# A change to a kernel

A Trainium2 kernel in raw Bass. Each change is traced through the code before it is run; then its result is given, and at the end why.

## The inputs

From the reference program:

~~~python
kernel_name = 'mk_conv_seq_d2_conv_nchw128_6e939a'
~~~

The reference program's inputs, by name, type and shape:

~~~text
x: float32 [4, 128, 64, 64]
L0_conv_ln1_w: float32 [128]
L0_conv_ln1_b: float32 [128]
L0_conv_qkv_w: float32 [384, 128]
L0_conv_proj_w: float32 [128, 128]
L0_conv_proj_b: float32 [128]
L0_conv_ln2_w: float32 [128]
L0_conv_ln2_b: float32 [128]
L0_conv_fc1_w: float32 [256, 128]
L0_conv_fc1_b: float32 [256]
L0_conv_fc2_w: float32 [128, 256]
L0_conv_fc2_b: float32 [128]
L1_conv_conv_w: float32 [128, 128, 3, 3]
L1_conv_conv_b: float32 [128]
L1_conv_gn_w: float32 [128]
L1_conv_gn_b: float32 [128]
L1_conv_in_proj_w: float32 [64, 16]
L1_conv_conv1d_w: float32 [32, 1, 4]
L1_conv_conv1d_b: float32 [32]
L1_conv_x_proj_w: float32 [33, 32]
L1_conv_dt_proj_w: float32 [32, 1]
L1_conv_dt_proj_b: float32 [32]
L1_conv_A_log: float32 [32, 16]
L1_conv_D: float32 [32]
L1_conv_out_proj_w: float32 [16, 32]
~~~

## The kernel

This version passes the check below. Parts that the changes do not touch are left out, as marked.

~~~python
from contextlib import ExitStack
import numpy as np
import concourse.bass as bass
from concourse import mybir
F32 = mybir.dt.float32
F16 = mybir.dt.float16
BF16 = mybir.dt.bfloat16
ALU = mybir.AluOpType
ACT = mybir.ActivationFunctionType
AX = mybir.AxisListType
C = 128
HEADS, HD = 4, 32
SIDE = 64
PAD = SIDE + 2
N = SIDE * SIDE
TC = 512
# ... lines 17 to 23 left out
NB = 8
TILES = 4 * NCH
GROUPS_J = 6
# ... lines 27 to 32 left out
def step_order(u):
    counts = {"R": (3, 2, 2), "first": (1, 1, 1), "last": (3, 2, 0, 3)}
    n = counts["first"][u] if u < 3 else counts["last"][u - 12] if u >= 12 else counts["R"][u % 3]
# ... lines 36 to 41 left out
    before = 2 if n == 3 else 1
# ... lines 43 to 47 left out
RING = ring_order()
# ... lines 49 to 54 left out
def consumed(J, u):
    last = (u + NB) // 3 + 1 if u < NB else GROUPS_J + (u - NB) // 3 + 1
    return J * GROUPS_J + last
START = 1
TWO = 2
L, F, E, ST_N, DCONV = 8, 16, 32, 16, 4
RB = 4
NM = N // TC
SLOTS = 11
FRONT = ("conv", "turn", "x0", "x1", "z0", "z1", "d0", "d1", "c", "u0", "u1")
BACK = ("y0", "y1", "o")
STEPS = range(1, L)
FOLDED = ST_N // 2
# ... lines 68 to 70 left out
WIDTHS = {"mean": 128, "ident": 128, "ones": 32, "wq": 384, "wk": 384, "wv": 128, "proj": 512, "spread": 128, "head_bias": 4,
          "w1": 256, "w2": 256, "vecs": len(VECS), "conv": 9 * 128, "xi": 256, "z": 256, "dt": 128, "bc": 128,
          "out": 64, "D": 128, "group": 128, "A": ST_N, "mask": E}
RAW = {"conv1d": 256, "dt_row": 128}
def build(nc, x_in, consts_in, raw_in, out, B):
    at, pos, raw_at, raw_pos = {}, 0, {}, 0
    for k, width in WIDTHS.items():
        at[k] = pos
# ... lines 79 to 82 left out
    with ExitStack() as ctx:
        sb = lambda name, shape, dt=F32: ctx.enter_context(nc.sbuf_tensor(name, shape, dt))
        sems = lambda names: [ctx.enter_context(nc.semaphore("s_" + name)) for name in names.split()]
# ... lines 86 to 88 left out
        expA = sb("expA", [128, ST_N])
        negA = sb("negA", [128, ST_N, E])
# ... lines 91 to 114 left out
        chi, clo = take([128], F16)[0:4, :], take([128], F16)[0:4, :]
        pcur = take([128])[0:96, :]
        used[0] = at_p
        xc, sq, rstd, z, xln = (take([2, TC]) for _ in range(5))
        lnv = take([TC])
        at_final = used[0]
        used[0] = 0
        xln2, hid = take([N]), take([4, TC])
        xc2, sq2, rstd2 = (take([NCH, TC]) for _ in range(3))
        used[0] = 0
        H = take([SLOTS, RB * ST_N * E])
        xcT, us, dtT = (take([2, L * 128]) for _ in range(3))
        sz = take([4, L * 128])
        dpos, mdt = take([L * 128]), take([L * 128])
        uT, yc, yT = dpos, mdt[:, 0:TC], mdt[:, TC:2 * TC]
        csb = take([2, L * RB * ST_N])
        ucb = take([2, 2 * 128])
        ymc, ymT = take([L * 128]), take([L * 128])
        prod, cb = take([2, RB * ST_N]), take([2 * RB])
        gs, gsums = take([8]), take([NM])
        used[0] = 0
        raw = take([raw_pos])
        used[0] = at_final
        fin = take([N])
        xr = x
        ps = ctx.enter_context(nc.psum_tensor("ps", [128, 8, TC], F32))
        w = lambda k: cst[:, at[k]:at[k] + WIDTHS[k]]
        vec = lambda k: cst[:, at["vecs"] + VECS.index(k):at["vecs"] + VECS.index(k) + 1]
        s_cst, s_raw, s_x0, s_x, s_out = sems("cst raw x0 x out")
        s_prep, s_fill = sems("prep fill")
        s_mean, s_xc, s_sq, s_var, s_ln, s_rstd, s_z, s_xln = sems("mean xc sq var ln rstd z xln")
        s_qk, s_q1, s_q2, s_v, s_v1 = sems("qk q1 q2 v v1")
        s_sm, s_red, s_cneg, s_ct, s_chi, s_clo, s_cdma = sems("sm red cneg ct chi clo cdma")
        s_st, s_p32, s_pair, s_acc, s_pv, s_oev = sems("st p32 pair acc pv oev")
        s_lns, s_rcp, s_bc, s_on, s_pcur, s_proj = sems("lns rcp bc on pcur proj")
        s_fc1, s_gelu, s_fc2, s_x2 = sems("fc1 gelu fc2 x2")
        s_fw, s_fr, s_bw, s_br = sems("fw fr bw br")
# ... lines 152 to 157 stand in the diff
        ST, OB = 0, 6
        RB3 = (4, 5, 7)
        FC1, FC2 = 2, 6
        MEAN4, VAR4 = 0, 4
        YB, BB = 4, 5
        BANK = {"conv": 6, "turn": 7, "x0": 6, "x1": 7, "z0": 6, "z1": 7, "d0": 6, "d1": 7, "c": 6, "y0": 7,
                "u0": 6, "u1": 7, "y1": 6, "o": 7}
        GB = 7
        block = ctx.enter_context(nc.Block())
        ds = bass.ds
        def front_read(M, what):
            return TWO + M * len(FRONT) + FRONT.index(what) + 1
        def back_read(M, what):
# ... lines 171 to 176 stand in the diff
            return H[:, slot(t, par), 1024 * pair:1024 * pair + 1024]
        def rows_n_e(ap):
            return ap.rearrange("p (r n e) -> p r n e", r=2, n=ST_N)
        def decay(pair):
            return ps[:, 2 * pair:2 * pair + 2, :].rearrange("p a b -> p (a b)")
        def over_e(ap, t, pair):
            ap = ap[:, 64 * t + 32 * pair:64 * t + 32 * pair + 32].rearrange("p (r n) -> p r n", r=2)
            return ap.unsqueeze(3).broadcast_to([128, 2, ST_N, E])
        def over_n(ap, t, pair):
            ap = ap[:, 128 * t + 64 * pair:128 * t + 64 * pair + 64].rearrange("p (r e) -> p r e", r=2)
            return ap.unsqueeze(2).broadcast_to([128, 2, ST_N, E])
        def ends(ap):
            return ap.rearrange("p (t x) -> p t x", t=L)[:, 0:L:L - 1, :]
        def v_psum():
            return ps[:, VB, :].rearrange("p (k h d) -> p k h d", k=4, h=HEADS)
        def v_rows(i):
            v = vst[:, :].rearrange("p (h k m) -> p k h m", h=HEADS, k=KB)
            return v[:, ds(i * 4, 4), :, :]
        def v_block(h, k):
            return vst[:, (h * KB + k) * HD:(h * KB + k) * HD + HD]
        def head_base(j):
            return (j & (NJ - NCH)) * TC
        def chunks(eng, body):
            with eng.Fori(0, NCH // 2 - 1) as t:
                body(2 * t, 0, True)
                body(2 * t + 1, 1, True)
            body(NCH - 2, 0, True)
            body(NCH - 1, 1, False)
        def mblocks(eng, body):
            body(0, 0, True, False)
            with eng.Fori(0, (NM - 2) // 2) as t:
                body(2 * t + 1, 1, False, False)
                body(2 * t + 2, 0, False, False)
            body(NM - 1, 1, False, True)
        def qchunks(eng, body):
            body(0, True, True, True)
            with eng.Fori(0, NJ - 3) as t:
# ... lines 214 to 229 left out
        def _(pe):
# ... lines 231 to 247 left out
            pe.sem_inc(s_pv, GROUPS_J)
            for q in (s_proj, s_fc2):
                pe.sem_inc(q, START)
            pe.sem_inc(s_sum, 3)
            pe.sem_inc(s_bw, len(BACK))
            pe.sem_inc(s_fc2, TWO - START)
            with pe.Fori(0, B) as b:
# ... lines 255 to 258 left out
                def qkv(i, par, more):
# ... lines 260 to 269 left out
                    for t in range(4):
                        mm = nc.tensor.matmul(ps[:, VB, 128 * t:128 * t + 128], xln[:, par, 128 * t:128 * t + 128],
                                              w("wv"), start=True, stop=True)
                    mm.then_inc(s_v, 1)
                chunks(pe, qkv)
                def max_tile(j, m, head, bank, free):
                    pe.wait_ge(s_red, free)
                    nc.tensor.matmul(ps[:, bank, :], qst[0:96, ds(j * TC + m // NCH * 128, 128)],
                                     kst[0:96, ds(head + m % NCH * TC, TC)],
                                     start=True, stop=True).then_inc(s_sm, 1)
                def scores(j, u, head):
# ... lines 281 to 284 left out
                    for t in range(2):
                        mm = nc.tensor.matmul(ps[:, ST + 2 * (u % 2) + t, :],
                                              kst[0:98, ds(head + (2 * u + t) * 128, 128)],
                                              qst[0:98, ds(j * TC, TC)], start=True, stop=True)
                    mm.then_inc(s_st, 1)
                def pv_round(j, h, r):
# ... lines 291 to 301 left out
                    mm = nc.tensor.matmul(ps[96:128, OB, :], w("ones"), acc[:, g % 2, TC * (r % 2):TC * (r % 2) + TC],
                                          start=(r == 0), stop=tail)
                    if r % 2 == 1 or tail:
                        mm.then_inc(s_pv, 1)
                def turn_max(J, bank, free):
                    pe.wait_ge(s_cneg, J + 1)
                    pe.wait_ge(s_red, free)
                    nc.tensor.transpose(ps[0:4, bank, 0:128], cneg[:, :], w("ident")).then_inc(s_ct, 1)
                def spread_sums(J, bank, free):
                    pe.wait_ge(s_rcp, J + 1)
                    pe.wait_ge(s_red, free)
                    nc.tensor.matmul(ps[0:96, bank, :], w("spread")[96:128, 0:96], rcp[96:128, :],
                                     start=True, stop=True).then_inc(s_bc, 1)
                def out_project(J, bank, free):
# ... lines 316 to 318 left out
                    nc.tensor.matmul(ps[:, bank, :], pcur[:, :], onrm[:, :],
# ... lines 320 to 325 left out
                for m in range(TILES):
                    at = TILES + 2 + m
                    max_tile(1, m, 0, RB3[at % 3], b * RING_IMAGE + at + 1)
# ... lines 329 to 383 left out
                def mlp(i, par, more):
# ... lines 385 to 389 left out
                    for n in range(2):
                        mm = nc.tensor.matmul(ps[:, FC2, :], w("w2")[:, 128 * n:128 * n + 128],
                                              hid[:, 2 * par + n, :], start=(n == 0), stop=(n == 1))
                    mm.then_inc(s_fc2, 1)
                chunks(pe, mlp)
                M0 = b * NM
                def conv(S, lo, hi):
                    M = M0 + S
# ... lines 398 to 400 left out
                    for n in range(lo, hi):
                        rows = x2[:, ds(8 * S + n // 3, 8), n % 3:n % 3 + SIDE]
                        mm = nc.tensor.matmul(ps[:, BANK["conv"], :].rearrange("p (r w) -> p r w", r=8),
                                              w("conv")[:, 128 * n:128 * n + 128], rows,
                                              start=(n == 0), stop=(n == 8))
                    if hi == 9:
                        mm.then_inc(s_fw, 1)
                def turn(S):
                    M = M0 + S
                    pe.wait_ge(s_fr, front_read(M, "conv"))
                    pe.wait_ge(s_br, back_read(M - 3, "o"))
                    for r in range(RB):
                        mm = nc.tensor.transpose(ps[:, BANK["turn"], 128 * r:128 * r + 128],
                                                 yc[:, 128 * r:128 * r + 128], w("ident"))
                    mm.then_inc(s_fw, 1)
                def xi_half(S, n):
                    pe.wait_ge(s_fr, front_read(M0 + S, "turn"))
                    for t in range(4 * n, 4 * n + 4):
                        for r in range(RB):
                            mm = nc.tensor.matmul(ps[32 * r:32 * r + 32, BANK[f"x{n}"], 128 * (t % 4):128 * (t % 4) + 128],
                                                  w("xi")[:, 32 * t:32 * t + 32], yT[:, 128 * r:128 * r + 128],
                                                  start=True, stop=True)
                    mm.then_inc(s_fw, 1)
                def z_pair(S, n):
                    pe.wait_ge(s_fr, front_read(M0 + S, f"x{n}"))
                    for r in range(2):
                        rows = ps[:, BANK[f"z{n}"], :].rearrange("p (t r e) -> p t r e", t=L, r=2)[:, :, r, :]
                        mm = nc.tensor.matmul(rows, yT[:, 256 * n + 128 * r:256 * n + 128 * r + 128],
                                              w("z").rearrange("p (t e) -> p t e", t=L), start=True, stop=True)
                    mm.then_inc(s_fw, 1)
                def dt_half(S, par, n):
                    pe.wait_ge(s_fr, front_read(M0 + S, f"z{n}"))
                    nc.tensor.matmul(ps[:, BANK[f"d{n}"], :], w("dt"), xcT[:, par, TC * n:TC * n + TC],
                                     start=True, stop=True).then_inc(s_fw, 1)
                def bc_columns(S, par, bank, lo):
                    some = w("bc").rearrange("p (r k) -> p r k", r=RB)[:, :, lo:lo + ST_N]
                    for t in range(L):
                        mm = nc.tensor.matmul(ps[:, bank, 64 * t:64 * t + 64].rearrange("p (r n) -> p r n", r=RB),
                                              xcT[:, par, 128 * t:128 * t + 128], some, start=True, stop=True)
                    return mm
                def c_columns(S, par):
                    pe.wait_ge(s_fr, front_read(M0 + S, "d0"))
                    bc_columns(S, par, BANK["c"], ST_N).then_inc(s_fw, 1)
                def b_columns(S, par):
                    pe.wait_ge(s_dbx, START + (M0 + S) * 14)
                    bc_columns(S, par, BB, 0).then_inc(s_b, 1)
                def turn_u(S, n):
                    M = M0 + S
                    if n == 0:
                        pe.wait_ge(s_u, M + 1)
                        pe.wait_ge(s_fr, front_read(M, "c"))
                    else:
                        pe.wait_ge(s_br, back_read(M - 2, "y0"))
                    for t in range(4):
                        at = TC * n + 128 * t
                        mm = nc.tensor.transpose(ps[:, BANK[f"u{n}"], 128 * t:128 * t + 128], uT[:, at:at + 128], w("ident"))
                    mm.then_inc(s_fw, 1)
                def decay_rates(S, par, t):
                    M = M0 + S
                    if t == 1:
                        pe.wait_ge(s_dt, START + M + 1)
                        pe.wait_ge(s_mul, START + M * 14)
                    else:
                        pe.wait_ge(s_add, M * 12 + 2 * (t - 1))
                    for r in range(RB):
                        mm = nc.tensor.matmul(ps[:, r, :], dtT[32 * r:32 * r + 32, par, 128 * t:128 * t + 128],
                                              negA[32 * r:32 * r + 32, :, :].rearrange("p n e -> p (n e)"),
# ... lines 468 to 484 stand in the diff
                    if lo == 0:
                        pe.wait_ge(s_fold, 7 * M + (7 if 7 in ts else 3))
                    runs = [(slot(ts[0], par), ts)]
                    if len(ts) == 4 and par:
                        runs = [(slot(4, par), ts[:2]), (slot(6, par), ts[2:])]
                    for n in range(lo, hi):
                        for at, some in runs:
                            k = len(some)
                            of = H[:, at:at + k, :].rearrange("p s (q n e) -> p s q n e", q=RB, n=ST_N)[:, :, :, n, :]
                            to = ps[:, YB, 128 * (some[0] % 4):128 * (some[0] % 4) + 128 * k]
                            mm = nc.tensor.matmul(to.rearrange("p (s q e) -> p s q e", s=k, q=RB), w("ident"), of,
                                                  start=False,
                                                  stop=(n == FOLDED - 1 and ts != (2, 3) and some is runs[-1][1]))
                    if hi == FOLDED:
                        mm.then_inc(s_sum, 1)
                def sum_23(S, par, lo, hi):
                    sum_states(S, (2, 3), par, lo, hi)
                def sum_1(S, par):
# ... lines 503 to 508 stand in the diff
                    if has_front:
                        pe.wait_ge(s_fr, front_read(M + 2, "u0" if n else "d1"))
                    pe.wait_ge(s_br, back_read(M - 1, "o"))
                    for t in range(4):
                        at = TC * n + 128 * t
                        mm = nc.tensor.transpose(ps[:, BANK[f"y{n}"], 128 * t:128 * t + 128], ymc[:, at:at + 128], w("ident"))
                    mm.then_inc(s_bw, 1)
                def out_project(S, has_front):
                    M = M0 + S
                    pe.wait_ge(s_br, back_read(M, "y1"))
                    if has_front:
                        pe.wait_ge(s_fr, front_read(M + 2, "u1"))
                    rows = ps[:, BANK["o"], :].rearrange("p (r t f) -> p r t f", r=RB, t=L)
                    for t in range(L):
                        mm = nc.tensor.matmul(rows[:, :, t, :], ymT[:, 128 * t:128 * t + 128],
                                              w("out").rearrange("p (r f) -> p r f", r=RB), start=True, stop=True)
                    mm.then_inc(s_bw, 1)
                pe.wait_ge(s_x2, START + (b + 1) * NCH)
                conv(0, 0, 9)
                turn(0)
                for n in range(2):
                    xi_half(0, n)
                for n in range(2):
                    z_pair(0, n)
                for n in range(2):
                    dt_half(0, 0, n)
                c_columns(0, 0)
                b_columns(0, 0)
                for n in range(2):
                    turn_u(0, n)
                decay_rates(0, 0, 1)
                def scan_block(S, par, first, last):
                    other = 1 - par
                    decay_rates(S, par, 2)
                    if not last:
                        conv(S + 1, 0, 6)
                    decay_rates(S, par, 3)
                    if not last:
                        conv(S + 1, 6, 9)
                    if not first:
                        direct(S - 1, other, 1)
                        sum_4567(S - 1, other, 0, 1)
                    if not last:
                        turn(S + 1)
                    decay_rates(S, par, 4)
                    if not first:
                        sum_4567(S - 1, other, 1, 2)
                    if not last:
                        for n in range(2):
                            xi_half(S + 1, n)
                        for n in range(2):
                            z_pair(S + 1, n)
                    if not first:
                        sum_4567(S - 1, other, 2, 3)
                    decay_rates(S, par, 5)
                    if not last:
                        for n in range(2):
                            dt_half(S + 1, other, n)
                    if not first:
                        sum_4567(S - 1, other, 3, FOLDED)
                    decay_rates(S, par, 6)
                    if not last:
                        c_columns(S + 1, other)
                    if not first:
                        turn_y(S - 1, 0, not last)
                    direct(S, par, 0)
                    sum_23(S, par, 0, 2)
                    decay_rates(S, par, 7)
                    if not last:
                        for n in range(2):
                            turn_u(S + 1, n)
                        b_columns(S + 1, other)
                        decay_rates(S + 1, other, 1)
                    sum_23(S, par, 2, 4)
                    if not first:
                        turn_y(S - 1, 1, not last)
                    sum_23(S, par, 4, FOLDED)
                    sum_1(S, par)
# ... lines 587 to 595 stand in the diff
                nc.tensor.matmul(ps[:, GB, 0:NM], w("group"), gsums[:, :], start=True, stop=True).then_inc(s_gmm, 1)
                pe.wait_ge(s_gsq, b + 1)
                nc.tensor.matmul(ps[:, GB, 0:1], w("group"), gs[:, 2:3], start=True, stop=True).then_inc(s_gvv, 1)
        @block.scalar
        def _(act):
            def square(par, L):
                act.wait_ge(s_xc, START + L + 1)
                nc.scalar.activation(sq[:, par, :], xc[:, par, :], ACT.Square).then_inc(s_sq, 1)
            def inverse_deviation(par, L):
                act.wait_ge(s_var, L + 1)
                nc.scalar.activation(lnv[:, :], ps[:, VAR, :], ACT.Ln, bias=vec("eps")).then_inc(s_ln, 1)
                act.wait_ge(s_ln, START + L + 1)
                nc.scalar.activation(rstd[:, par, :], lnv[:, :], ACT.Exp, scale=-0.5).then_inc(s_rstd, 1)
            act.wait_ge(s_cst, 16)
            for q in (s_ln, s_oev, s_gelu, s_v1):
                act.sem_inc(q, START)
            act.sem_inc(s_gelu, 2)
            act.sem_inc(s_fr, TWO)
            act.sem_inc(s_br, TWO + 2 * len(BACK))
            nc.scalar.activation(expA[:, :], w("A"), ACT.Exp).then_inc(s_prep, 1)
            act.wait_ge(s_prep, 5)
            with act.Fori(0, B) as b:
                L0 = b * 2 * NCH
                nc.scalar.preload_act_table_set("natural_log_exp_and_others")
                square(0, L0)
                inverse_deviation(0, L0)
                def qkv(i, par, more):
                    L = L0 + i
                    K = (b * NCH + i) * 2 * HEADS
                    if more:
                        square(1 - par, L + 1)
                    for k in range(2 * HEADS):
                        if k == HEADS and more:
                            inverse_deviation(1 - par, L + 1)
                        act.wait_ge(s_qk, K + k + 1)
                        st = qst if k < HEADS else kst
                        h = k % HEADS
                        nc.scalar.activation(st[0:96, ds(i * TC + h * N, TC)], ps[0:96, QK + h, :],
# ... lines 634 to 686 left out
                M0 = b * NM
                def front(S, what):
                    act.wait_ge(s_fw, (M0 + S) * len(FRONT) + FRONT.index(what) + 1)
                    return ps[:, BANK[what], :]
                def conv_rows(S):
                    act.wait_ge(s_dt, START + M0 + S)
# ... lines 693 to 695 left out
                def silus(S, par):
# ... lines 697 to 699 left out
                    if not (isinstance(S, int) and S < 4):
                        act.wait_ge(s_gate, 2 * (M0 + S) - 3)
                    for n in range(2):
                        to = gates_of(S).rearrange("p (t x) -> p t x", t=L)[:, :, 64 * n:64 * n + 64]
                        nc.scalar.activation(to, front(S, f"z{n}").rearrange("p (t x) -> p t x", t=L),
                                             ACT.Silu).then_inc(s_fr, 1)
                    nc.scalar.preload_act_table_set("natural_log_exp_and_others")
                def dt_parts(S):
                    for n in range(2):
                        half = slice(TC * n, TC * n + TC)
                        bank = front(S, f"d{n}")
                        nc.scalar.activation(mdt[:, half], bank, ACT.Abs, bias=vec("dt_b")).then_inc(s_m, 1)
                        nc.scalar.activation(dpos[:, half], bank, ACT.Relu, bias=vec("dt_b")).then_inc(s_fr, 1)
                def soft_dt(S):
                    M = M0 + S
# ... lines 715 to 718 left out
                def c_rows(S, par):
                    act.wait_ge(s_hc, 14 * (M0 + S) + 1)
                    nc.scalar.activation(csb[:, par, :], front(S, "c"), ACT.Copy).then_inc(s_fr, 1)
# ... lines 722 to 724 left out
                def decays(S, t):
                    for pair in range(2):
                        act.wait_ge(s_da, (M0 + S) * 14 + 2 * (t - 1) + pair + 1)
                        nc.scalar.activation(decay(pair), decay(pair), ACT.Exp).then_inc(s_ex, 1)
                def back(S, what):
                    act.wait_ge(s_bw, len(BACK) + (M0 + S) * len(BACK) + BACK.index(what) + 1)
# ... lines 731 to 744 left out
                def scan_block(S, par, first, last):
# ... lines 746 to 748 left out
                    if not last:
# ... lines 750 to 752 left out
                    if not last:
                        silus(S + 1, other)
                    decays(S, 5)
                    if not last:
# ... lines 757 to 759 left out
                    if not last:
# ... lines 761 to 764 left out
                    if not last:
                        u_rows(S + 1, other)
                    if not last:
# ... lines 768 to 772 left out
                gated_rows(NM - 1, 0)
                gated_rows(NM - 1, 1)
                out_rows(NM - 1)
                nc.scalar.preload_act_table_set("natural_log_exp_and_others")
                act.wait_ge(s_br, back_read(M0 + NM - 1, "o"))
# ... lines 778 to 789 left out
        def _(dve):
# ... lines 791 to 794 left out
            def normalise(par, L):
                dve.wait_ge(s_rstd, L + 1)
                nc.vector.tensor_tensor(z[:, par, :], xc[:, par, :], rstd[:, par, :], ALU.mult).then_inc(s_z, 1)
            dve.sem_inc(s_q2, 4)
            dve.sem_inc(s_red, RING_START)
            for q in (s_xc, s_on, s_x2, s_mul, s_dbx):
                dve.sem_inc(q, START)
            dve.sem_inc(s_gate, 3)
# ... lines 803 to 806 left out
            nc.vector.tensor_tensor(w("xi"), w("xi"), r("conv1d"), ALU.mult).then_inc(s_prep, 1)
            nc.vector.tensor_tensor(w("dt"), w("dt"), r("dt_row"), ALU.mult).then_inc(s_prep, 1)
            dve.wait_ge(s_prep, 4)
            nc.vector.tensor_tensor(negA[:, :, :], expA[:, :].unsqueeze(2).broadcast_to([128, ST_N, E]),
                                    w("mask").unsqueeze(1).broadcast_to([128, ST_N, E]), ALU.mult).then_inc(s_prep, 1)
            dve.wait_ge(s_prep, 5)
            with dve.Fori(0, B) as b:
# ... lines 814 to 816 left out
                def qkv(i, par, more):
                    L = L0 + i
# ... lines 819 to 821 left out
                    for k in range(2 * HEADS):
# ... lines 823 to 828 left out
                        nc.vector.scalar_tensor_tensor(out=low, in0=ps[r:r + 32, QK + h, :], scalar=QS, in1=low,
                                                       op0=ALU.mult, op1=ALU.subtract).then_inc(s_q2, 1)
                chunks(dve, qkv)
                def reduce_tile(j, m, bank):
                    T = (b * NJ + j) * TILES + m
                    dve.wait_ge(s_sm, T + 1)
                    nc.vector.tensor_reduce(mx[:, m:m + 1], ps[:, bank, :], AX.X,
# ... lines 836 to 840 left out
                def max_rows(J, bank, first=False):
# ... lines 842 to 844 left out
                    turned = ps[0:4, bank, 0:128]
                    nc.vector.tensor_scalar(chi[:, :], turned, 1.0 / ROW, None, ALU.mult).then_inc(s_chi, 1)
                    dve.wait_ge(s_chi, J + 1)
                    nc.vector.scalar_tensor_tensor(out=clo[:, :], in0=turned, scalar=1.0 / ROW, in1=chi[:, :],
                                                   op0=ALU.mult, op1=ALU.subtract).then_inc(s_clo, 1)
                    dve.wait_ge(s_clo, J + 1)
                    dve.sem_inc(s_red, 2)
                def scale_sums(J, bank):
                    dve.wait_ge(s_bc, J + 1)
                    nc.vector.tensor_tensor(onrm[:, :], osb[0:96, :], ps[0:96, bank, :],
                                            ALU.mult).then_inc(s_on, 1)
                    dve.wait_ge(s_on, START + J + 1)
                    dve.sem_inc(s_red, 1)
                def add_heads(j, J, bank):
                    dve.wait_ge(s_proj, START + J + 1)
                    xs = x[:, ds((j & (NCH - 1)) * TC, TC)]
                    nc.vector.scalar_tensor_tensor(out=xs, in0=ps[:, bank, :], scalar=w("head_bias")[:, ds(j // NCH, 1)], in1=xs,
                                                   op0=ALU.add, op1=ALU.add).then_inc(s_red, 1)
                def not_used(j, real):
                    dve.wait_ge(s_red, RING_START + b * RING_IMAGE + RING_FIRST + j * len(RING) + sum(real))
                    dve.sem_inc(s_red, len(RING) - sum(real))
# ... lines 866 to 872 left out
                def attend(j, first, has_next, has_max):
                    J = b * NJ + j
                    real = ring_real(first, has_next, has_max)
                    bank = lambda what: RB3[RING.index(what) % 3]
# ... lines 877 to 879 left out
                    for u in range(UNITS):
                        for m in step_order(u):
                            if has_max and not isinstance(m, str):
                                reduce_tile(j + 2, m, bank(m))
                        if u == 1 and has_next:
                            max_rows(J + 1, bank("turn"))
                        if u == 8 and not first:
                            scale_sums(J - 1, bank("spread"))
                        if u == 11 and not first:
                            add_heads(j - 1, J - 1, bank("project"))
# ... lines 890 to 895 left out
                dve.sem_inc(s_red, 1)
# ... lines 897 to 903 left out
                for i in range(NCH):
# ... lines 905 to 908 left out
                    nc.vector.tensor_tensor(xc2[:, i, :], xc2[:, i, :], rstd2[:, i, :], ALU.mult).then_inc(s_z, 1)
                def mlp(i, par, more):
                    G = b * NCH + i
                    dve.wait_ge(s_fc2, TWO + G + 1)
                    nc.vector.scalar_tensor_tensor(
# ... lines 914 to 916 left out
                        op0=ALU.add, op1=ALU.add).then_inc(s_x2, 1)
                chunks(dve, mlp)
                M0 = b * NM
                def inputs(S, par, t):
                    M = M0 + S
                    dve.wait_ge(s_b, M + 1)
                    dve.wait_ge(s_fr, front_read(M, "u1" if t >= 4 else "u0"))
                    if t in (2, 3):
                        dve.wait_ge(s_sum, 3 * M + 1)
                    if t == 6:
                        dve.wait_ge(s_sum, 3 * M + 3)
                    for pair in range(2):
                        nc.vector.tensor_tensor(rows_n_e(states(t, par, pair)), over_n(us[:, par, :], t, pair),
                                                over_e(ps[:, BB, :], t, pair), ALU.mult).then_inc(s_dbx, 1)
                def decayed(S, par, t):
                    M = M0 + S
                    for pair in range(2):
                        dve.wait_ge(s_ex, M * 14 + 2 * (t - 1) + pair + 1)
                        if t == 1:
                            dve.wait_ge(s_dbx, START + M * 14 + pair + 1)
                        else:
                            dve.wait_ge(s_add, M * 12 + 2 * (t - 2) + pair + 1)
                        if t == L - 1:
                            dve.wait_ge(s_sum, 3 * M + 3)
                        to = decay(pair) if t < L - 1 else states(t, par, pair)
                        nc.vector.tensor_tensor(to, decay(pair), states(t - 1, par, pair), ALU.mult).then_inc(s_mul, 1)
                def added(S, par, t):
                    M = M0 + S
                    for pair in range(2):
                        dve.wait_ge(s_mul, START + M * 14 + 2 * (t - 1) + pair + 1)
                        dve.wait_ge(s_dbx, START + M * 14 + 2 * t + pair + 1)
                        to = states(t, par, pair)
                        nc.vector.tensor_tensor(to, decay(pair), to, ALU.add).then_inc(s_add, 1)
                def dots(S, par):
                    M = M0 + S
                    dve.wait_ge(s_fr, front_read(M, "c"))
                    nc.vector.tensor_tensor(prod[:, :, :], ends(csb[:, par, :]), ends(ps[:, BB, :]), ALU.mult).then_inc(s_prod, 1)
                    dve.wait_ge(s_prod, M + 1)
# ... lines 955 to 965 stand in the diff
                dots(0, 0)
                def scan_block(S, par, first, last):
                    other = 1 - par
                    for t in STEPS:
                        decayed(S, par, t)
                        if t < L - 1:
                            added(S, par, t)
                        if t < L - 2:
                            inputs(S, par, t + 1)
                        if t == 1 and not first:
                            gate(S - 1, other, 0)
                        if t == 5 and not first:
                            gate(S - 1, other, 1)
                    if not last:
                        inputs(S + 1, other, 0)
# ... lines 981 to 988 stand in the diff
                nc.vector.tensor_scalar(gs[:, 5:6], gs[:, 4:5], vec("gn_w"), None, ALU.mult).then_inc(s_gsc2, 1)
                dve.wait_ge(s_gsc2, b + 1)
                nc.vector.scalar_tensor_tensor(out=gs[:, 6:7], in0=gs[:, 1:2], scalar=gs[:, 5:6], in1=vec("gn_b"),
                                               op0=ALU.mult, op1=ALU.add).then_inc(s_gsc, 1)
                for n in range(4):
                    dve.wait_ge(s_gxp, b * 4 + n + 1)
                    rows = fin[:, 1024 * n:1024 * n + 1024].rearrange("p (r w) -> p r w", r=16)
                    nc.vector.tensor_tensor(rows, rows,
                                            x2[:, 16 * n + 1:16 * n + 17, 1:SIDE + 1], ALU.add).then_inc(s_fin, 1)
        @block.gpsimd
        def _(pool):
            def affine(par, L, norm):
                pool.wait_ge(s_z, L + 1)
                pool.sem_inc(s_seen, 1)
                nc.gpsimd.tensor_scalar(xln[:, par, :], z[:, par, :], vec(f"ln{norm}_w"), vec(f"ln{norm}_b"),
                                        ALU.mult, ALU.add).then_inc(s_xln, 1)
            pool.wait_ge(s_cst, 16)
            pool.sem_inc(s_dt, START)
            pool.sem_inc(s_ucb, START)
            pool.sem_inc(s_hc, 15)
            def ones_of_k():
                nc.gpsimd.memset(kst[96:128, :], ROW).then_inc(s_fill, 1)
            ones_of_k()
            with pool.Fori(0, B) as b:
                L0 = b * 2 * NCH
                pool.wait_ge(s_fill, b + 1)
                affine(0, L0, 1)
                def qkv(i, par, more):
                    if more:
                        affine(1 - par, L0 + i + 1, 1)
                chunks(pool, qkv)
                def weights(j, J):
                    pool.wait_ge(s_proj, START + J)
                    pool.sem_inc(s_seen, 1)
                    nc.gpsimd.tensor_copy(pcur[:, :], w("proj")[0:96, ds((j & (NJ - NCH)) * (128 // NCH), 128)]).then_inc(s_pcur, 1)
                def attend(j, first, has_next, has_max):
                    J = b * NJ + j
                    if not first:
                        weights(j - 1, J - 1)
                    for g in range(GROUPS_J - 1):
# ... lines 1029 to 1031 left out
                        pool.sem_inc(s_seen, 1)
                        nc.gpsimd.tensor_tensor(acc[:, g % 2, :], p32[:, u % NB, :], p32[:, (u + 1) % NB, :],
                                                ALU.add).then_inc(s_pair, 1)
                        pool.wait_ge(s_p32, J * UNITS + u + 3)
                        pool.wait_ge(s_pair, J * (GROUPS_J - 1) + g + 1)
                        nc.gpsimd.tensor_tensor(acc[:, g % 2, :], acc[:, g % 2, :], p32[:, (u + 2) % NB, :],
                                                ALU.add).then_inc(s_acc, 1)
                    pool.wait_ge(s_p32, (J + 1) * UNITS)
                    pool.wait_ge(s_pv, J * GROUPS_J + GROUPS_J + 4)
                    pool.sem_inc(s_seen, 1)
                    nc.gpsimd.tensor_tensor(acc[:, 1, 0:TC], p32[:, (UNITS - 1) % NB, 0:TC],
                                            p32[:, (UNITS - 1) % NB, TC:2 * TC], ALU.add).then_inc(s_acc, 1)
                qchunks(pool, attend)
                weights(NJ - 1, b * NJ + NJ - 1)
                L2 = L0 + NCH
                for i in range(NCH):
                    pool.wait_ge(s_z, L2 + i + 1)
                    pool.sem_inc(s_seen, 1)
                    nc.gpsimd.tensor_scalar(xln2[:, i * TC:i * TC + TC], xc2[:, i, :], vec("ln2_w"), vec("ln2_b"),
                                            ALU.mult, ALU.add).then_inc(s_xln, 1)
                M0 = b * NM
                def dt_u(S, par):
                    M = M0 + S
                    pool.wait_ge(s_l, M + 1)
                    pool.wait_ge(s_fr, front_read(M, "d1"))
                    nc.gpsimd.tensor_tensor(dtT[:, par, :], dpos[:, :], mdt[:, :], ALU.add).then_inc(s_dt, 1)
                    pool.wait_ge(s_dt, START + M + 1)
                    nc.gpsimd.tensor_tensor(uT[:, :], dtT[:, par, :], xcT[:, par, :], ALU.mult).then_inc(s_u, 1)
                def direct(S, par):
                    pool.wait_ge(s_cb, M0 + S + 1)
                    pool.wait_ge(s_fr, front_read(M0 + S, "u1"))
                    nc.gpsimd.tensor_tensor(ucb[:, par, :].rearrange("p (t r e) -> p t r e", t=2, r=RB),
                                            ends(us[:, par, :]).rearrange("p t (r e) -> p t r e", r=RB),
                                            cb[:, :].rearrange("p (t r) -> p t r", t=2).unsqueeze(3).broadcast_to([128, 2, RB, E]),
                                            ALU.mult).then_inc(s_ucb, 1)
                def times_c(S, par, t, pair):
                    pool.wait_ge(s_mul, START + (M0 + S) * 14 + 2 * min(t, L - 2) + pair + 1)
                    of = rows_n_e(states(t, par, pair))
                    nc.gpsimd.tensor_tensor(of, of, over_e(csb[:, par, :], t, pair), ALU.mult).then_inc(s_hc, 1)
                def fold(S, par, t):
                    pool.wait_ge(s_hc, 15 + (M0 + S) * 14 + 2 * t)
                    half = H[:, slot(t, par), :].rearrange("p (q k x) -> p q k x", q=RB, k=2)
                    nc.gpsimd.tensor_tensor(half[:, :, 0, :], half[:, :, 0, :], half[:, :, 1, :], ALU.add).then_inc(s_fold, 1)
# ... lines 1075 to 1086 stand in the diff
                ones_of_k()
        @block.sync
        def _(sp):
            sp.dma_start(cst[:, :], consts_in).then_inc(s_cst, 16)
            sp.dma_start(raw[:, :], raw_in).then_inc(s_raw, 16)
            sp.sem_inc(s_out, START)
            def load(b, n):
                rows = x_in[ds(b, 1), :, 16 * n:16 * n + 16, :] if not isinstance(b, int) else \
                    x_in[b:b + 1, :, 16 * n:16 * n + 16, :]
                sp.dma_start(x[:, 1024 * n:1024 * n + 1024],
                             rows.rearrange("a c h w -> c (a h w)")).then_inc(s_x if n else s_x0, 16)
            for n in range(4):
                load(0, n)
            def send_rows(j, J):
                sp.wait_ge(s_clo, J + 1)
                sp.sem_inc(s_step, 1)
                for n, part in enumerate((chi, clo)):
                    dst = qst[96 + n:97 + n, ds(j * TC, TC)]
                    sp.dma_start(dst, part[:, :]).then_inc(s_cdma, 16)
            def image(b, last):
                send_rows(0, b * NJ)
                with sp.Fori(1, NJ) as j:
                    send_rows(j, b * NJ + j)
                for n in range(4):
                    if not last:
                        sp.wait_ge(s_gxp, 4 * b + n + 1)
                        sp.sem_inc(s_step, 1)
                        load(b + 1, n)
                    sp.wait_ge(s_fin, 4 * b + n + 1)
                    sp.sem_inc(s_step, 1)
                    sp.dma_start(out[ds(b, 1), :, 16 * n:16 * n + 16, :].rearrange("a c h w -> c (a h w)"),
                                 fin[:, 1024 * n:1024 * n + 1024]).then_inc(s_out, 16)
            if B > 1:
                with sp.Fori(0, B - 1) as b:
                    image(b, False)
            image(B - 1, True)
            sp.wait_ge(s_out, START + B * 64)
def layout(inp):
# ... lines 1125 to 1128 left out
    parts["ident"] = np.eye(128, dtype=np.float32)
# ... lines 1130 to 1144 left out
    M = lambda k: g["L1_conv_" + k]
    parts["conv"] = M("conv_w").transpose(1, 2, 3, 0).reshape(C, 9 * C)
    in_w = M("in_proj_w")
    xi, taps, gate = (np.zeros((L, F, L, E), np.float32) for _ in range(3))
    for t in range(L):
        gate[t, :, t, :] = in_w[E:].T
# ... lines 1151 to 1154 left out
    parts["xi"], parts["z"] = xi.reshape(128, 256), gate.reshape(128, 256)
    x_w = M("x_proj_w")
    dt_col, dt_row, bc, o_w = (np.zeros((4, E, 4, n), np.float32) for n in (E, E, 2 * ST_N, F))
# ... lines 1158 to 1188 left out
~~~

## The check

Each version is built for the chip and then run in the instruction-level simulator with its race detector on. The run must end, and the outputs must be finite and agree with the reference within bounds. A version can fail by a data race, a semaphore race, a deadlock, NaN or inf, wrong values, a read of memory that it has not written, or a refusal by the build. The simulator fills memory that was never written with NaN and refuses most reads of bytes that still belong to an earlier tile. The race detector takes semaphore waits and drains, with what follows from them, as order. Queue order serves between TensorE's matmuls and transposes, except in the row-tile case below; on another engine it does not order a compute instruction's write after an earlier compute instruction's read, whatever the distance. It also counts as data races, when nothing orders them, two engines on one PSUM bank and 32-partition quadrant, reads included; two matmuls from different row tiles of one tiling mode into one bank and quadrant; and two Pool instructions in which different Q7 cores both read or both write the same 16 partitions, the cores being counted from each operand's start partition. A wait on an engine's compute instruction covers its earlier compute instructions. Most reads of SBUF or PSUM bytes last written under another tensor's name are refused, padding included.

## Change 1, to the kernel above

~~~diff
--- before.py
+++ after.py
@@ -152,6 +152,7 @@
         s_m, s_e, s_l, s_dt, s_u, s_b = sems("m e l dt u b")
         s_da, s_ex, s_mul, s_add, s_dbx, s_hc, s_fold, s_sum = sems("da ex mul add dbx hc fold sum")
         s_prod, s_cb, s_ucb, s_gate = sems("prod cb ucb gate")
+        s_hc7, s_fold7 = sems("hc7 fold7")
         s_gmm, s_gmu, s_gsq, s_gvv, s_gln, s_grs, s_gsc2, s_gsc, s_gxp, s_fin = sems("gmm gmu gsq gvv gln grs gsc2 gsc gxp fin")
         s_seen, s_step = sems("seen step")
         MEAN, VAR, QK, VB = 0, 1, 2, 6
@@ -171,6 +172,8 @@
             return TWO + (M + 2) * len(BACK) + BACK.index(what) + 1
         def slot(t, par):
             return {1: 8, 4: 9, 5: 10}[t] if par and t in (1, 4, 5) else t
+        def y_bank(half, last):
+            return BB if half and last else YB
         def gates_of(S):
             return sz.rearrange("p a b -> p (a b)")[:, ds((S & 3) * (L * 128), L * 128)]
         def states(t, par, pair):
@@ -468,17 +471,21 @@
                                               start=True, stop=True)
                         if r % 2 == 1:
                             mm.then_inc(s_da, 1)
-                def direct(S, par, half):
-                    M = M0 + S
-                    pe.wait_ge(s_gate, 3 + 2 * M + half)
+                def direct(S, par, half, last=False):
+                    M = M0 + S
+                    bank = y_bank(half, last)
+                    if bank == YB:
+                        pe.wait_ge(s_gate, 3 + 2 * M + half)
+                    else:
+                        pe.wait_ge(s_dbx, START + M * 14 + 14)
                     if half == 0:
                         pe.wait_ge(s_ucb, START + M + 1)
                     for t in range(4):
-                        nc.tensor.matmul(ps[:, YB, 128 * t:128 * t + 128],
+                        nc.tensor.matmul(ps[:, bank, 128 * t:128 * t + 128],
                                          xcT[:, par, TC * half + 128 * t:TC * half + 128 * t + 128], w("D"),
                                          start=(t == 0), stop=False)
                     at = 384 if half else 0
-                    nc.tensor.matmul(ps[:, YB, at:at + 128], w("ident"), ucb[:, par, 128 * half:128 * half + 128],
+                    nc.tensor.matmul(ps[:, bank, at:at + 128], w("ident"), ucb[:, par, 128 * half:128 * half + 128],
                                      start=False, stop=False)
                 def sum_states(S, ts, par, lo, hi):
                     M = M0 + S
@@ -503,6 +510,19 @@
                     sum_states(S, (1,), par, 0, FOLDED)
                 def sum_4567(S, par, lo, hi):
                     sum_states(S, (4, 5, 6, 7), par, lo, hi)
+                def sum_last(S, par, t):
+                    M = M0 + S
+                    if t < L - 1:
+                        pe.wait_ge(s_fold, 7 * M + t)
+                    else:
+                        pe.wait_ge(s_fold7, b + 1)
+                    of = H[:, slot(t, par), :].rearrange("p (q n e) -> p q n e", q=RB, n=ST_N)
+                    to = ps[:, y_bank(1, True), 128 * (t % 4):128 * (t % 4) + 128].rearrange("p (q e) -> p q e", q=RB)
+                    for n in range(FOLDED):
+                        mm = nc.tensor.matmul(to, w("ident"), of[:, :, n, :], start=False,
+                                              stop=(t == L - 1 and n == FOLDED - 1))
+                    if t == L - 1:
+                        mm.then_inc(s_sum, 1)
                 def turn_y(S, n, has_front):
                     M = M0 + S
                     pe.wait_ge(s_gate, 3 + 2 * M + n + 1)
@@ -587,9 +607,12 @@
                     if not first:
                         out_project(S - 1, not last)
                 mblocks(pe, scan_block)
-                direct(NM - 1, 1, 1)
+                direct(NM - 1, 1, 1, True)
+                for t in (4, 5):
+                    sum_last(NM - 1, 1, t)
                 turn_y(NM - 1, 0, False)
-                sum_4567(NM - 1, 1, 0, FOLDED)
+                for t in (6, 7):
+                    sum_last(NM - 1, 1, t)
                 turn_y(NM - 1, 1, False)
                 out_project(NM - 1, False)
                 pe.wait_ge(s_br, back_read(M0 + NM - 1, "o"))
@@ -955,11 +978,19 @@
                     dve.wait_ge(s_ucb, START + M)
                     nc.vector.tensor_reduce(cb[:, :], prod[:, :, :].rearrange("p t (r n) -> p (t r) n", n=ST_N), AX.X,
                                             ALU.add).then_inc(s_cb, 1)
-                def gate(S, par, n):
+                def times_c_last(S, par, pair):
+                    dve.wait_ge(s_mul, START + (M0 + S) * 14 + 2 * (L - 2) + pair + 1)
+                    of = rows_n_e(states(L - 1, par, pair))
+                    nc.vector.tensor_tensor(of, of, over_e(csb[:, par, :], L - 1, pair), ALU.mult).then_inc(s_hc7, 1)
+                def fold_last(par):
+                    dve.wait_ge(s_hc7, 2 * b + 2)
+                    half = H[:, slot(L - 1, par), :].rearrange("p (q k x) -> p q k x", q=RB, k=2)
+                    nc.vector.tensor_tensor(half[:, :, 0, :], half[:, :, 0, :], half[:, :, 1, :], ALU.add).then_inc(s_fold7, 1)
+                def gate(S, par, n, last=False):
                     M = M0 + S
                     dve.wait_ge(s_sum, 3 * M + 5 + n)
                     dve.wait_ge(s_bw, len(BACK) * M + n + 1)
-                    nc.vector.tensor_tensor(ymc[:, TC * n:TC * n + TC], ps[:, YB, :], gates_of(S)[:, TC * n:TC * n + TC],
+                    nc.vector.tensor_tensor(ymc[:, TC * n:TC * n + TC], ps[:, y_bank(n, last), :], gates_of(S)[:, TC * n:TC * n + TC],
                                             ALU.mult).then_inc(s_gate, 1)
                 inputs(0, 0, 0)
                 inputs(0, 0, 1)
@@ -981,8 +1012,11 @@
                         inputs(S + 1, other, 1)
                         dots(S + 1, other)
                 mblocks(dve, scan_block)
+                for pair in range(2):
+                    times_c_last(NM - 1, 1, pair)
+                fold_last(1)
                 gate(NM - 1, 1, 0)
-                gate(NM - 1, 1, 1)
+                gate(NM - 1, 1, 1, True)
                 dve.wait_ge(s_gmm, b + 1)
                 nc.vector.tensor_reduce(gs[:, 1:2], ps[:, GB, 0:NM], AX.X, ALU.add, negate=True).then_inc(s_gmu, 1)
                 dve.wait_ge(s_grs, b + 1)
@@ -1075,12 +1109,17 @@
                 dt_u(0, 0)
                 def scan_block(S, par, first, last):
                     direct(S, par)
-                    for t in STEPS:
+                    for t in STEPS[:-1] if last else STEPS:
                         times_c(S, par, t, 0)
                         times_c(S, par, t, 1)
                         if t == 4 and not last:
                             dt_u(S + 1, 1 - par)
                         fold(S, par, t)
+                    if last:
+                        pool.wait_ge(s_fold7, b + 1)
+                        pool.wait_ge(s_fold, 7 * (M0 + S) + 6)
+                        pool.sem_inc(s_hc, 2)
+                        pool.sem_inc(s_fold, 1)
                 mblocks(pool, scan_block)
                 pool.wait_ge(s_sum, 3 + (M0 + NM) * 3)
                 pool.sem_inc(s_seen, 1)
~~~

### Trace

**Step 1. The diff, hunk by hunk.**
- Semaphores: adds `s_hc7` and `s_fold7`.
- Helper: `y_bank(half, last)` gives `BB` (5) for half 1 of the last block, else `YB` (4).
- PE `direct`: gains a `last` flag. For bank 5 it waits on `s_dbx` instead of `s_gate`.
- PE `sum_last`: sums one `t` from one H slot into columns 128*(t%4) of bank 5. It waits on `s_fold` or `s_fold7`, and t=7 increments `s_sum`.
- PE tail: `direct(...,True)`, sums 4 and 5, `turn_y` 0, sums 6 and 7, `turn_y` 1.
- DVE: adds `times_c_last` and `fold_last` on slot 7. `gate` picks its bank.
- DVE tail: calls these before the two gates.
- Pool: the last block runs t=1..6, then waits and adds 2 to `s_hc` and 1 to `s_fold`.

**Step 2. Semaphore supply and host code.** The printed lists hold about 80 names, against the 256 on the core, of which some are reserved. `STEPS[:-1]` slices `range(1, 8)` to 1..6. `b` is each engine's own loop register.

**Step 3. Is bank 5 free when `direct` writes it?** Its readers in the scan are `inputs` and `dots`. `inputs` runs for t=0..6, two increments each, so 14 per block. With START=1, block M ends at 1+14M+14, exactly the value in `pe.wait_ge(s_dbx, START + M * 14 + 14)`. For b=0, M=7 that is 113, from `inputs(7,1,6)` pair 1. `dots(7,1)` was issued on DVE in block 6, and a wait on an engine's compute instruction covers its earlier compute instructions. `dots` for an eighth block does not exist (`if not last`). The last `b_columns` write is PE's own and its group is closed. No two engines meet here.

**Step 4. Could that wait hang?** `inputs(7,1,6)` waits `s_sum >= 3M+3`. `s_sum` starts at 3. Block M's PE stream completes `sum_4567(M-1)` (3M+3), `sum_23` (3M+4) and `sum_1` (3M+5), all before the tail. The decays up to t=7 are also issued before it. No cycle.

**Step 5. PSUM bits in bank 5.** `start=(t == 0)` clears the bank's bits over all four quadrants, since the output has 128 partitions. The writes for t=1..3 find clear bits and overwrite. The `ucb` matmul at column 384 and all `sum_last` matmuls have `start=False` and accumulate. No other group opens in bank 5 before gate 1. Half 1's `ucb` is covered by the earlier `direct(S, par, 0)`, which waited on `s_ucb`.

**Step 6. Shapes and slots of `sum_last`.** With par 1, t=4,5,6,7 map to slots 9,10,6,7. The old runs were `(slot(4),(4,5))` and `(slot(6),(6,7))`, hence the same slots. `of[:, :, n, :]` is 4 by 32, `to` is 4 by 32, and n runs over the 8 folded rows. Columns are 0, 128, 256 and 384, as before. Only the final matmul has stop=True; the old code likewise set stop only on the last run, so half-1 columns 0..255 had none with par 1.

**Step 7. Are the folded data ready?** Pool's `fold(t)` brings `s_fold` to 7M+t, so `7 * M + t` for t=4,5,6 matches. For t=7, `s_fold7 >= b+1` matches one `fold_last` per image.

**Step 8. DVE's product for t=7.** `decayed(7)` writes states(7) and increments `s_mul` to 1+14M+12+pair+1. `times_c_last` waits for START+14M+2*6+pair+1, the same value. That closes the same-engine read after write, which the Trainium skill's VectorE page says the DRAIN does not make safe. `csb[:, 1, :]` was written by ACT's `c_rows(7)`. DVE passed `front_read(M, "c")` in `dots(7,1)`, so that read is ordered. Operands are SBUF fp32 from partition 0, legal for DVE. `fold_last` waits 2b+2, after both products.

**Step 9. Does another engine still touch slot 7?** Pool skips t=7. Block 6's fold and PE's sum of that slot finished before `decayed(7)` wrote it, by its `s_sum >= 3M+3`. PE reads it only after `s_fold7`. Pool's t=6 works on slot 6 after `s_mul` of `decayed(7)`.

**Step 10. Are the hand-made increments ordered?** Pool completes 12 `times_c`, giving 15+14M+12. The wait `s_fold >= 7M+6` means fold 6 completed, and fold 6 waited for `s_hc` 15+14M+12. So the `sem_inc` of 2 cannot pass an unfinished increment. The result is 15+14(M+1). `s_fold` goes from 7M+6 to 7M+7. Both follow `s_fold7`, so a later reader of `s_hc` also gets DVE's t=7 products. Next image, `c_rows` for block M'=8b+9 waits 14M'+1 = 15+14(8b+8), exactly this total. Hidden users of either semaphore see unchanged values.

**Step 11. Does the new tail cycle?** DVE: products, fold, gate 0, gate 1. The first three need only `s_mul`, which DVE already produced. Gate 0 needs `s_sum` 3M+5, from `sum_1(7)`, already in PE's stream ahead. PE: bank-5 `direct`, sums 4 and 5 (Pool folds 4 and 5, which need no gate), then `turn_y` 0 on gate 0. PE sums 6 and 7 need Pool fold 6 and `s_fold7`. Gate 1 needs 3M+6, from `sum_last(7)`. Pool's last waits need DVE's fold and its own. Every edge points forward.

**Step 12. The removed gate wait.** The old half-1 `direct` waited for gate 0 because it reused bank 4. Now PE writes nothing in bank 4 until after `turn_y` 0, which waits for `s_gate` 3+2M+1. Did Pool's later `memset` of kst rely on gate 0 through the final `s_sum`? `sum_last(7)` is issued after `turn_y` 0's wait, so the final `s_sum` still implies gate 0. DVE's reads of `csb` and writes of slot 7 reach Pool through `s_fold7`.

**Step 13. Next use of bank 5.** Gate 1 reads it on DVE. PE passes `s_gate >= 3+2M+2` in `turn_y` 1 before any next-image matmul, so reuse of the bank is ordered. ACT's group-norm lines are left out; `s_gsc` follows all new DVE work.

**Step 14. Weighing.** Values, counts and slots agree in every traced place. The riskiest new access is the `direct` write to bank 5 without a gate wait, closed by `pe.wait_ge(s_dbx, START + M * 14 + 14)`. Next is Pool's increment on DVE's behalf, closed by its waits on `s_fold7` and `s_fold`. The forecast is a pass, with the left-out lines as the remaining risk.

Verdict before the run: it passes the check (chance of passing: 88 in 100).

### Result

The version passed the check. It also gave the right result on a Trainium2 chip.

## Why change 1 passed

A near version failed with a semaphore race:

~~~text
SemaphoreRace: PE (I-4875) waits for semaphore $159 s_fold >= 55, which can be met by Pool (I-9463) (incremented it to 55) and also by Pool (I-9466) (incremented it to 56): on hardware the wait may pass after either.
~~~

From that version to this one:

~~~diff
--- before.py
+++ after.py
@@ -1118,4 +1118,5 @@
                     if last:
                         pool.wait_ge(s_fold7, b + 1)
+                        pool.wait_ge(s_fold, 7 * (M0 + S) + 6)
                         pool.sem_inc(s_hc, 2)
                         pool.sem_inc(s_fold, 1)
~~~

The riskiest place is Pool's hand-made `pool.sem_inc(s_fold, 1)`, which stands in for the t=7 fold now done on DVE. PE still counts Pool's folds: `sum_last` waits `s_fold >= 7 * M + t`, and for M=7, t=6 that is 55.

In the near version only `pool.wait_ge(s_fold7, b + 1)` stood before the increments. It says that DVE's fold ended and says nothing about Pool's own fold 6. The message names Pool I-9463, which brought `s_fold` to 55 (by the count, the t=6 fold), and I-9466, which brought it to 56 (likely the `sem_inc`). If the latter lands while fold 6 is in flight, 54 becomes 55 and PE may sum slot 6 too early.

The only differing line, `pool.wait_ge(s_fold, 7 * (M0 + S) + 6)`, makes Pool wait for 55 first. Only fold 6 can then supply 55.

The rule comes from the message: an increment that a wait did not count but that could also meet it must be ordered after that wait or after the increments that the wait counted. The Trainium skill's PSUM page gives the mechanism: sequencer-only instructions wait for dispatch, not completion, of earlier engine work.

This version passed in the simulator and on the chip. The near version on a chip: not run.

The trace in hindsight. Step 10 decided it: it saw that the `s_fold` wait proves fold 6 complete before either hand-made increment. It spelled out the danger for `s_hc` and not the exposed reader, PE's wait for 55; step 7 matched that count without asking who else could supply it. Step 11 is false in "The first three need only `s_mul`": `fold_last` waits `s_hc7 >= 2 * b + 2`, supplied by the two products just before it, so there is still no cycle. These counts recount correctly: 113 in step 3, 3M+3 to 3M+5 in step 4, 15+14(8b+8) in step 10. Step 13 left ACT's unprinted lines open; the pass settles that doubt for the check, and the right result on the chip agrees.

To carry over. When work moves to another engine and the old engine pays its count with a bare `sem_inc`, check that the bare one is ordered after the old engine's last real increment on that semaphore, by a wait that covers it or an explicit drain, or that it is ordered after the reader's wait, since otherwise a reader waiting for that value could be met by the bare one.
